# Lean attention: weighted sum moved to token-major 64×64 tiles, with the softmax denominator as an extra column of v and a transpose before the output projection

A Trainium2 kernel in Tile, reviewed for correctness before it was run.

## The reference

~~~python
import numpy as np
import jax
import jax.numpy as jnp
def _softmax(x, axis=-1):
    return jax.nn.softmax(x, axis=axis)
def _gelu(x):
    return jax.nn.gelu(x, approximate=True)
def _silu(x):
    return jax.nn.silu(x)
def _sigmoid(x):
    return jax.nn.sigmoid(x)
def _layernorm(x, axis=-1, eps=1e-5):
    m = jnp.mean(x, axis=axis, keepdims=True)
    v = jnp.var(x, axis=axis, keepdims=True)
    return (x - m) / jnp.sqrt(v + eps)
def _scatter_add(tgt, idx, src, axis=0):
    return tgt.at[idx].add(src)
def _segment_sum(src, seg, n):
    return jax.ops.segment_sum(src, seg, n)
kernel_name = 'mk_adj_preln_d4_adj_256_296781'
def setup_inputs(seed: int = 0):
    np.random.seed(seed)
    _w = jnp.asarray
    def _rec_inputs():
        import jax
        import jax.numpy as jnp
        _gk = jax.random.key(seed)
        x = -0.000929 + 1 * jax.random.normal(jax.random.fold_in(_gk, 1), (128, 64, 256), jnp.float32)
        _a = jax.random.bernoulli(jax.random.fold_in(_gk, 2), 0.125, (128, 64, 64))
        _a = jnp.logical_or(_a, jnp.swapaxes(_a, -1, -2))
        _a = jnp.logical_or(_a, jnp.eye(64, dtype=bool))
        _af = _a.astype(jnp.float32)
        adj = _af
        _nm = jnp.ones((128, 64), dtype=bool)
        nodemask = jnp.where(_nm, 1.0, 0.0).astype(jnp.float32)
        return x, adj, nodemask
    x, adj, nodemask = _rec_inputs()
    def _L0_gnn_setup():
        import jax, jax.numpy as jnp
        import numpy as np
        B, N = (1, 4096)
        D_IN, D_OUT, H = (256, 256, 8)
        HD = D_OUT // H
        NEG = -9000000000000000.0
        def _xavier(key, shape):
            lim = np.sqrt(6.0 / (shape[0] + shape[1])).astype(np.float32)
            return jax.random.uniform(key, shape, jnp.float32, -lim, lim)
        key = jax.random.key(seed)
        ks = jax.random.split(key, 8)
        x = jax.random.normal(ks[0], (B, N, D_IN), jnp.float32)
        adj = (jax.random.uniform(ks[1], (B, N, N)) < 0.05).astype(jnp.float32)
        idx = jnp.arange(N)
        adj = adj.at[:, idx, idx].set(1.0)
        Wq = _xavier(ks[2], (D_IN, D_OUT))
        bq = jnp.zeros((D_OUT,), jnp.float32)
        Wk = _xavier(ks[3], (D_IN, D_OUT))
        bk = jnp.zeros((D_OUT,), jnp.float32)
        Wv = _xavier(ks[4], (D_IN, D_OUT))
        bv = jnp.zeros((D_OUT,), jnp.float32)
        Wo = _xavier(ks[5], (D_OUT, D_OUT))
        bo = jnp.zeros((D_OUT,), jnp.float32)
        return dict(x=x, adj=adj, Wq=Wq, bq=bq, Wk=Wk, bk=bk, Wv=Wv, bv=bv, Wo=Wo, bo=bo)
    _L0_gnn_all = _L0_gnn_setup()
    _L0_gnn_in = {k: v for k, v in _L0_gnn_all.items() if k in ('Wq', 'bq', 'Wk', 'bk', 'Wv', 'bv', 'Wo', 'bo', )}
    del _L0_gnn_all
    def _L1_gnn_setup():
        import math
        import jax, jax.numpy as jnp
        import numpy as np
        HIDDEN = 256
        HEADS = 8
        HEAD_DIM = HIDDEN // HEADS
        key = jax.random.key(seed)
        ks = jax.random.split(key, 8)
        b, n = (2, 4096)
        node_state = jax.random.normal(ks[0], (b, n, HIDDEN), dtype=jnp.float32)
        adjacency = jax.random.uniform(ks[1], (b, n, n), dtype=jnp.float32)
        s = 1.0 / math.sqrt(HIDDEN)
        Wq = jax.random.uniform(ks[2], (HIDDEN, HIDDEN), jnp.float32, -s, s)
        Wk = jax.random.uniform(ks[3], (HIDDEN, HIDDEN), jnp.float32, -s, s)
        Wv = jax.random.uniform(ks[4], (HIDDEN, HIDDEN), jnp.float32, -s, s)
        Wo = jax.random.uniform(ks[5], (HIDDEN, HIDDEN), jnp.float32, -s, s)
        bo = jax.random.uniform(ks[6], (HIDDEN,), jnp.float32, -s, s)
        return {'node_state': node_state, 'adjacency': adjacency, 'Wq': Wq, 'Wk': Wk, 'Wv': Wv, 'Wo': Wo, 'bo': bo}
    _L1_gnn_all = _L1_gnn_setup()
    _L1_gnn_in = {k: v for k, v in _L1_gnn_all.items() if k in ('Wq', 'Wk', 'Wv', 'Wo', 'bo', )}
    del _L1_gnn_all
    def _L2_gnn_setup():
        import jax, jax.numpy as jnp
        import numpy as np
        B, N, D, C, L = (64, 512, 256, 256, 5)
        EDGE_P = 0.02
        def _gru_cell(m, h, w_ih, w_hh, b_ih, b_hh):
            gi = m @ w_ih.T + b_ih
            gh = h @ w_hh.T + b_hh
            i_r, i_z, i_n = jnp.split(gi, 3, axis=-1)
            h_r, h_z, h_n = jnp.split(gh, 3, axis=-1)
            r = jax.nn.sigmoid(i_r + h_r)
            z = jax.nn.sigmoid(i_z + h_z)
            n = jnp.tanh(i_n + r * h_n)
            return (1.0 - z) * n + z * h
        key = jax.random.key(seed)
        ks = jax.random.split(key, 8)
        x = jax.random.normal(ks[0], (B, N, D), dtype=jnp.float32)
        adj = (jax.random.uniform(ks[1], (B, N, N)) < EDGE_P).astype(jnp.float32)
        mask = jnp.ones((B, N), dtype=jnp.float32)
        s = 1.0 / np.sqrt(C).astype(np.float32)
        weight = jax.random.uniform(ks[2], (L, C, C), minval=-s, maxval=s, dtype=jnp.float32)
        w_ih = jax.random.uniform(ks[3], (3 * C, C), minval=-s, maxval=s, dtype=jnp.float32)
        w_hh = jax.random.uniform(ks[4], (3 * C, C), minval=-s, maxval=s, dtype=jnp.float32)
        b_ih = jax.random.uniform(ks[5], (3 * C,), minval=-s, maxval=s, dtype=jnp.float32)
        b_hh = jax.random.uniform(ks[6], (3 * C,), minval=-s, maxval=s, dtype=jnp.float32)
        return dict(x=x, adj=adj, mask=mask, weight=weight, w_ih=w_ih, w_hh=w_hh, b_ih=b_ih, b_hh=b_hh)
    _L2_gnn_all = _L2_gnn_setup()
    _L2_gnn_in = {k: v for k, v in _L2_gnn_all.items() if k in ('weight', 'w_ih', 'w_hh', 'b_ih', 'b_hh', )}
    del _L2_gnn_all
    def _L3_gnn_setup():
        import jax, jax.numpy as jnp
        import numpy as np
        B, N, D = (4, 4096, 256)
        DENSITY = 32.0 / N
        key = jax.random.key(seed)
        kx, ka, k1, k2, k3, k4 = jax.random.split(key, 6)
        x = jax.random.normal(kx, (B, N, D), dtype=jnp.float32)
        adj = (jax.random.uniform(ka, (B, N, N)) < DENSITY).astype(jnp.float32)
        scale = 0.02
        theta = scale * jax.random.normal(k1, (D, D), dtype=jnp.float32)
        W_h = scale * jax.random.normal(k2, (D, D), dtype=jnp.float32)
        W_t = scale * jax.random.normal(k3, (D, D), dtype=jnp.float32)
        b_t = scale * jax.random.normal(k4, (D,), dtype=jnp.float32)
        return {'x': x, 'adj': adj, 'theta': theta, 'W_h': W_h, 'W_t': W_t, 'b_t': b_t}
    _L3_gnn_all = _L3_gnn_setup()
    _L3_gnn_in = {k: v for k, v in _L3_gnn_all.items() if k in ('theta', 'W_h', 'W_t', 'b_t', )}
    del _L3_gnn_all
    return {
        "x": x,
        "adj": adj,
        "nodemask": nodemask,
        "L0_gnn_Wq": _L0_gnn_in["Wq"],
        "L0_gnn_bq": _L0_gnn_in["bq"],
        "L0_gnn_Wk": _L0_gnn_in["Wk"],
        "L0_gnn_bk": _L0_gnn_in["bk"],
        "L0_gnn_Wv": _L0_gnn_in["Wv"],
        "L0_gnn_bv": _L0_gnn_in["bv"],
        "L0_gnn_Wo": _L0_gnn_in["Wo"],
        "L0_gnn_bo": _L0_gnn_in["bo"],
        "L1_gnn_Wq": _L1_gnn_in["Wq"],
        "L1_gnn_Wk": _L1_gnn_in["Wk"],
        "L1_gnn_Wv": _L1_gnn_in["Wv"],
        "L1_gnn_Wo": _L1_gnn_in["Wo"],
        "L1_gnn_bo": _L1_gnn_in["bo"],
        "L2_gnn_weight": _L2_gnn_in["weight"],
        "L2_gnn_w_ih": _L2_gnn_in["w_ih"],
        "L2_gnn_w_hh": _L2_gnn_in["w_hh"],
        "L2_gnn_b_ih": _L2_gnn_in["b_ih"],
        "L2_gnn_b_hh": _L2_gnn_in["b_hh"],
        "L3_gnn_theta": _L3_gnn_in["theta"],
        "L3_gnn_W_h": _L3_gnn_in["W_h"],
        "L3_gnn_W_t": _L3_gnn_in["W_t"],
        "L3_gnn_b_t": _L3_gnn_in["b_t"],
    }
def reference(x, adj, nodemask, L0_gnn_Wq, L0_gnn_bq, L0_gnn_Wk, L0_gnn_bk, L0_gnn_Wv, L0_gnn_bv, L0_gnn_Wo, L0_gnn_bo, L1_gnn_Wq, L1_gnn_Wk, L1_gnn_Wv, L1_gnn_Wo, L1_gnn_bo, L2_gnn_weight, L2_gnn_w_ih, L2_gnn_w_hh, L2_gnn_b_ih, L2_gnn_b_hh, L3_gnn_theta, L3_gnn_W_h, L3_gnn_W_t, L3_gnn_b_t):
    import jax
    import jax.numpy as jnp
    def _L0_gnn_ref(x, adj, Wq, bq, Wk, bk, Wv, bv, Wo, bo):
        import jax, jax.numpy as jnp
        import numpy as np
        B, N = (1, 4096)
        D_IN, D_OUT, H = (256, 256, 8)
        HD = D_OUT // H
        NEG = -9000000000000000.0
        def _xavier(key, shape):
            lim = np.sqrt(6.0 / (shape[0] + shape[1])).astype(np.float32)
            return jax.random.uniform(key, shape, jnp.float32, -lim, lim)
        b, n, _ = x.shape
        def split_heads(t):
            return t.reshape(b, n, H, HD).transpose(0, 2, 1, 3)
        q = split_heads(x @ Wq + bq)
        k = split_heads(x @ Wk + bk)
        v = split_heads(x @ Wv + bv)
        scores = jnp.einsum('bhqd,bhkd->bhqk', q, k) / np.float32(np.sqrt(HD))
        scores = jnp.where(adj[:, None, :, :] > 0, scores, jnp.float32(NEG))
        attn = jax.nn.softmax(scores, axis=-1)
        out = jnp.einsum('bhqk,bhkd->bhqd', attn, v)
        out = out.transpose(0, 2, 1, 3).reshape(b, n, D_OUT)
        return out @ Wo + bo
    def _L1_gnn_ref(node_state, adjacency, Wq, Wk, Wv, Wo, bo):
        import math
        import jax, jax.numpy as jnp
        import numpy as np
        HIDDEN = 256
        HEADS = 8
        HEAD_DIM = HIDDEN // HEADS
        b, n, _ = node_state.shape
        def split_heads(x):
            return x.reshape(b, n, HEADS, HEAD_DIM).transpose(0, 2, 1, 3)
        q = split_heads(node_state @ Wq.T)
        k = split_heads(node_state @ Wk.T)
        v = split_heads(node_state @ Wv.T)
        scores = jnp.einsum('bhqd,bhkd->bhqk', q, k) / math.sqrt(HEAD_DIM)
        log_adj = jnp.log(adjacency + 1e-06)
        scores = scores + log_adj[:, None, :, :]
        attn = jax.nn.softmax(scores, axis=-1)
        out = jnp.einsum('bhqk,bhkd->bhqd', attn, v)
        out = out.transpose(0, 2, 1, 3).reshape(b, n, HIDDEN)
        return out @ Wo.T + bo
    def _L2_gnn_ref(x, adj, mask, weight, w_ih, w_hh, b_ih, b_hh):
        import jax, jax.numpy as jnp
        import numpy as np
        B, N, D, C, L = (64, 512, 256, 256, 5)
        EDGE_P = 0.02
        def _gru_cell(m, h, w_ih, w_hh, b_ih, b_hh):
            gi = m @ w_ih.T + b_ih
            gh = h @ w_hh.T + b_hh
            i_r, i_z, i_n = jnp.split(gi, 3, axis=-1)
            h_r, h_z, h_n = jnp.split(gh, 3, axis=-1)
            r = jax.nn.sigmoid(i_r + h_r)
            z = jax.nn.sigmoid(i_z + h_z)
            n = jnp.tanh(i_n + r * h_n)
            return (1.0 - z) * n + z * h
        A = (adj != 0).astype(x.dtype)
        h = x
        for l in range(weight.shape[0]):
            m = jnp.einsum('bnd,de->bne', h, weight[l])
            agg = jnp.einsum('bij,bid->bjd', A, m)
            h = _gru_cell(agg, h, w_ih, w_hh, b_ih, b_hh)
        return h * mask[..., None]
    def _L3_gnn_ref(x, adj, theta, W_h, W_t, b_t):
        import jax, jax.numpy as jnp
        import numpy as np
        B, N, D = (4, 4096, 256)
        DENSITY = 32.0 / N
        in_degrees = jnp.sum(jnp.abs(adj), axis=-1)
        norm = ((in_degrees + 1e-06) ** (-0.5))[..., None]
        f_hom = jnp.einsum('bnd,de->bne', x, theta) * norm
        f_hom = jnp.einsum('bnm,bmd->bnd', adj, f_hom) * norm
        f_het = jnp.einsum('bnd,de->bne', x, W_h)
        gate = jax.nn.sigmoid(jnp.einsum('bnd,de->bne', x, W_t) + b_t)
        out = gate * f_hom + (1.0 - gate) * f_het
        return jax.nn.elu(out)
    h = jnp.maximum(_layernorm(x, axis=-1), 0.0)
    x = x + _L0_gnn_ref(h, adj, L0_gnn_Wq, L0_gnn_bq, L0_gnn_Wk, L0_gnn_bk, L0_gnn_Wv, L0_gnn_bv, L0_gnn_Wo, L0_gnn_bo)
    h = jnp.maximum(_layernorm(x, axis=-1), 0.0)
    x = x + _L1_gnn_ref(h, adj, L1_gnn_Wq, L1_gnn_Wk, L1_gnn_Wv, L1_gnn_Wo, L1_gnn_bo)
    h = jnp.maximum(_layernorm(x, axis=-1), 0.0)
    x = x + _L2_gnn_ref(h, adj, nodemask, L2_gnn_weight, L2_gnn_w_ih, L2_gnn_w_hh, L2_gnn_b_ih, L2_gnn_b_hh)
    h = jnp.maximum(_layernorm(x, axis=-1), 0.0)
    x = x + _L3_gnn_ref(h, adj, L3_gnn_theta, L3_gnn_W_h, L3_gnn_W_t, L3_gnn_b_t)
    return x
~~~

## The kernel before

This version passed the check below.

Parts that the change does not touch are left out, as marked.

~~~python
import math
from contextlib import ExitStack, contextmanager
import concourse.bass as bass
import concourse.tile as tile
from concourse import mybir
from concourse.masks import make_identity
from concourse._compat import with_exitstack
F32 = mybir.dt.float32
AF = mybir.ActivationFunctionType
ALU = mybir.AluOpType
AX = mybir.AxisListType
P = 128
D = 256
NODES = 64
HEADS = 8
HD = 32
PAIRS = 4
TOK = PAIRS * P
HALF = TOK // 2
ADJ_GROUPS = 2
X_BUFS = 4
LAYERS = 5
EPS = 1e-5
NEG = -9000000000000000.0
AFTER = {"PE": 210, "DVE": 125, "ACT": 145, "POOL": 90, "SP": 2500}
TO_PE, TO_POOL = 120, 60
HOLD = {"DVE": 60, "POOL": 95}
GROUP = 157000
WIDE, T64, T32, TURN = range(4)
CHANGE = ((0, 95, 95, 0), (250, 30, 135, 200), (237, 135, 30, 187), (0, 95, 95, 0))
BESIDE = 0.45
ALONE = 0.15
TURNING = 0.25
AHEAD = 2.15
FRONT = 0.1
FRONT_LAST = 0.25
FRONT_SPAN = 0.95
BACK = -0.1
BACK_LAST = 0.35
BACK_SPAN = 0.65
STEP = 0.0
STEP_LAST = -0.1
STEP_SPAN = 0.5
LOCK = 0.3
BACK_END = 0.1
ENTRY = -0.05
FIRST = -1.2
FIRST_SPAN = 1.2
ORDER = (0, 0, 1, 0, 1, 0)
FUSE = -1.1
FUSE_SPAN = 0.25
WEIGH = (655, 1100)
MASK_UP = 2.0 ** 32
SUM_DOWN = 2.0 ** -42
WEIGH_UP = 2.0 ** 52
Y_DOWN = 2.0 ** -94
def mm(n, count=1):
    return count * 2 * max(n / 1.2 + 2.5, 112)
def dve(n, ptr=0):
    return n * 1.042 + 68 + 60 * ptr
def act(n, ptr=0):
    return n * 0.833 + 60 + 105 * ptr
def gps(n, two=True):
    return n * 1.9 + 330 if two else n * 1.1 + 200
class Val:
    def __init__(self, slots, name, shape):
        self.slots, self.name, self.shape = slots, name, shape
# ... lines 68 to 71 left out
class Slots:
    def __init__(self, pool, tag, n, in_order):
        self.pool, self.tag = pool, tag
        self.free = [(0.0, i) for i in range(n)]
        self.queue = [] if in_order else None
    def may(self, val):
        return self.queue is None or self.queue[0] is val
    def take(self, val):
        self.free.sort()
        _, val.slot = self.free.pop(0)
        if self.queue is not None:
            self.queue.pop(0)
        val.tile = self.pool.tile(val.shape, F32, tag=f"{self.tag}_{val.slot}", name=val.name)
class Op:
    __slots__ = ("eng", "cost", "lat", "fn", "key", "left", "users", "ready", "vals", "port", "mode", "leaves")
class Plan:
    def __init__(self):
        self.ops, self.at = [], 0.0
    @contextmanager
    def strand(self, base, span=1.0):
# ... lines 92 to 94 left out
        for op in self.ops[first:]:
            op.key = base + span * op.key / total
    def add(self, eng, cost, fn, reads=(), writes=(), lat=None, early=0.0, holds=(), port=False, mode=WIDE, leaves=None):
        op = Op()
        op.eng, op.cost, op.fn, op.users, op.ready = eng, cost, fn, [], 0.0
        op.lat = AFTER[eng] if lat is None else lat
        op.port, op.mode, op.leaves = port, mode, mode if leaves is None else leaves
        op.key = self.at - early
        if eng == "PE":
            self.at += cost
        deps, vals = set(), []
        items = [(False, r) for r in reads] + [(True, w) for w in writes]
        items = [(wr, it if isinstance(it, tuple) else (it, None)) for wr, it in items]
        for wr, (v, part) in items:
            if v not in vals:
                vals.append(v)
            for table in (v.writers, v.readers) if wr else (v.writers,):
                for k, ops in table.items():
                    if part is None or k is None or k == part:
                        deps.update(ops)
        for wr, (v, part) in items:
# ... lines 116 to 119 left out
            else:
                v.readers.setdefault(part, []).append(op)
        for v in holds:
            vals.append(v)
            for ops in v.readers.values():
                deps.update(ops)
# ... lines 126 to 140 left out
    @staticmethod
    def shift(last, mode, small):
        if mode in (T64, T32):
            return -BESIDE if last in (T64, T32) else ALONE if small < 2 else 0.0
# ... lines 145 to 212 left out
def gnn_stack_kernel(tc: tile.TileContext, a: dict, out: bass.AP):
    nc = tc.nc
    with tc.tile_pool(name="flag", bufs=1) as keep:
        flag = keep.tile([P, 1], mybir.dt.int32, name="flag")
# ... lines 217 to 221 left out
def network(ctx: ExitStack, tc: tile.TileContext, a: dict, out: bass.AP, flag):
# ... lines 223 to 232 left out
    work = ctx.enter_context(tc.tile_pool(name="work", bufs=1))
    dram = ctx.enter_context(tc.tile_pool(name="dram", bufs=1, space=bass.MemoryType.DRAM))
    psum = ctx.enter_context(tc.tile_pool(name="psum", bufs=1, space=bass.MemoryType.PSUM))
# ... lines 236 to 238 left out
    def new(tag, shape, n, name=None):
        if tag not in tags:
            home = psum if tag in ("a", "g") else dram if tag in ("gates", "kept") else work
            tags[tag] = Slots(home, tag, n, tag in ("g", "ht", "agg", "Ta", "Th", "gv", "qw", "hTQ", "qk", "kexp", "v"))
        return Val(tags[tag], name or tag, shape)
    def bank(name):
        return new("a", [P, 512], 4, name)
    def gate(name):
        return new("g", [P, TOK], 4, name)
    def pe(cost, fn, reads, writes, early=0.0, holds=(), mode=WIDE, leaves=None):
        plan.add("PE", cost, fn, reads, writes, early=early, holds=holds, mode=mode, leaves=leaves)
    def vec(cost, fn, reads, writes, early=0.0):
        plan.add("DVE", cost, fn, reads, writes, early=early)
    def vec2(cost, fn, reads, writes, early=0.0):
        plan.add("DVE", cost, fn, reads, writes, early=early, port=True)
    def sca(cost, fn, reads, writes, early=0.0):
        plan.add("ACT", cost, fn, reads, writes, early=early)
    def pool(cost, fn, reads, writes, early=0.0, port=1):
        plan.add("POOL", cost, fn, reads, writes, early=early, port=port)
    def dma(kb, fn, reads, writes, n=1):
# ... lines 259 to 261 left out
    def load_adj(i):
        t = new("adjq", [P, n_adj, NODES], 2, f"adjq{i}")
        dma(256, lambda: nc.sync.dma_start(t.tile, adj_t[:, i * n_adj : (i + 1) * n_adj, :]), [], [t])
        adj_vals[i] = [t, None]
    def log_adj(i):
        t = adj_vals[i][0]
        l = adj_vals[i][1] = new("ladj", [P, n_adj, NODES], 2, f"ladj{i}")
        sca(2600 + act(n_adj * NODES, 1),
            lambda: nc.scalar.activation(l.tile, t.tile, AF.Ln, bias=few[:, :1]), [t, (few, 0)], [l])
    def load_x(g):
        t = new("x", [P, PAIRS, D], X_BUFS, f"x{g}")
        x_vals[g] = t
        for half in range(2):
            p = slice(2 * half, 2 * half + 2)
            dma(256, lambda p=p: nc.sync.dma_start(
                t[:, p, :], x_t[:, g * PAIRS + p.start : g * PAIRS + p.stop, :]),
                [], [(t, p.start), (t, p.start + 1)])
    def filled(tag, shape, value, on_dve=False):
        t = new(tag, shape, 1)
        n = 1
        for s in shape[1:]:
            n *= s
        if on_dve:
            vec2(n * 0.55 + 75, lambda: nc.vector.memset(t.tile, value), [], [t])
        else:
            pool(n * 0.88 + 50, lambda: nc.gpsimd.memset(t.tile, value), [], [t])
        return t
    def load_w(name, cols):
# ... lines 290 to 292 left out
    def load_row(name):
        t = new(f"r_{name}", [P, D], 1)
        ap = a[name]
        dma(128, lambda: nc.sync.dma_start(
            t.tile, bass.AP(tensor=ap.tensor, offset=ap.offset, ap=[[0, P], [1, D]])), [], [t])
        return t
    with plan.strand(-3.0, 0.1):
        few = new("few", [P, 8 + PAIRS], 1)
        def fill(n, key, value, rows=slice(0, P)):
            pool(60, lambda: nc.gpsimd.memset(few[rows, n], value), [], [(few, key)])
        fill(slice(0, 1), 0, 1e-6)
        fill(slice(1, 1 + PAIRS), 1, -0.5)
        parity, k_bias = PAIRS + 1, PAIRS + 3
        parity_sum = PAIRS + 7
        fill(slice(parity_sum, parity_sum + 1), 4, 1.0)
        fill(slice(parity, parity + 2), 2, 0.0)
        for q in range(4):
            fill(slice(parity + q % 2, parity + q % 2 + 1), 2, 1.0, slice(q * HD, (q + 1) * HD))
        if lean:
            ones = new("ones", [P, HD], 1)
            pool(100, lambda: nc.gpsimd.memset(ones.tile, SUM_DOWN), [], [ones])
            sure = new("sure", [P, 2 * n_groups, 2, 2], 1)
        ident = new("ident", [P, P], 1)
        pool(600, lambda: make_identity(nc, ident.tile), [], [ident])
        warm = bank("warm")
        def turn_ident():
            for _ in range(20):
                nc.tensor.transpose(warm[:, :P], ident.tile, ident.tile)
        pe(4000, turn_ident, [ident], [warm])
        n_rows = 18 + n_pairs
        rows = new("f", [n_rows, P], 1, "rows")
        def fill_rows():
            r0 = 0
            for name in (*(f"L0_gnn_b{c}" for c in order_qkv[:2]), "L2_gnn_b_ih", "L2_gnn_b_hh", "L0_gnn_bv"):
                n = a[name].shape[0] // P
                nc.scalar.dma_start(rows.tile[r0 : r0 + n, :], a[name].rearrange("(r p) -> r p", p=P))
                r0 += n
            nc.scalar.dma_start(rows.tile[r0 : r0 + n_pairs, :],
                                nodemask.rearrange("(t a) n -> t (a n)", a=2))
        plan.add("ACT", 2600, fill_rows, [], [rows], lat=6200)
        load_x(0)
        first = [new("h", [P, 2, 2, D], 4, f"w_{n}") for n in ("qk0", "qk1", "v")]
# ... lines 335 to 342 left out
        def load_gw(l):
            t = new(("sg", "sg", "sn", "sn", "Th")[l], [P, 2, D], 2 if l < 4 else 1, f"gw_{l}")
            dma(256, lambda: nc.sync.dma_start(
                t.tile, a["L2_gnn_weight"][l].rearrange("(c p) e -> p c e", p=P)), [], [t])
            gw.append(t)
        load_gw(0)
        of_first[0].append(load_first(0, 2))
        w_ih = []
        for c, tag in enumerate(("ht", "agg")):
            t = new(tag, [P, 3 * D], 2 if tag == "ht" else 1, f"w_ih{c}")
            dma(384, lambda c=c, t=t: nc.sync.dma_start(
                t.tile, a["L2_gnn_w_ih"][c * P : (c + 1) * P, :]), [], [t])
            w_ih.append(t)
        attn = [(load_w("L0_gnn_Wo", D), load_row("L0_gnn_bo"))]
        for l in range(1, LAYERS):
            load_gw(l)
        load_x(1)
        of_first[1] = [load_first(1, i) for i in range(3)]
        attn.append((load_w("L1_gnn_Wo", D), load_row("L1_gnn_bo")))
        w_hh = new("w_hh", [P, 3, 7, P], 1)
        def load_hh():
# ... lines 364 to 368 left out
    with plan.strand(-0.99, 0.1):
        cols = new("cols", [P, n_rows], 1)
        pc = bank("pc")
        pe(120, lambda: nc.tensor.transpose(pc[:, :n_rows], rows.tile, ident[:n_rows, :n_rows]),
           [rows, ident], [pc])
        vec(200, lambda: nc.vector.tensor_copy(cols.tile, pc[:, :n_rows]), [pc], [cols])
        for c in range(2):
            vec(70, lambda c=c: nc.vector.tensor_scalar(
                few[:, k_bias + 2 * c : k_bias + 2 * c + 2], few[:, parity : parity + 2], cols[:, 2 + c : 3 + c],
                None, op0=ALU.mult), [(few, 2), cols], [(few, 3 + c)])
    with plan.strand(-0.9, 0.1):
        w_o, bo = attn[0]
        bvb = new("e", [P, 4, P], 4, "bvb") if lean else new("aT", [P, 4, P], 2, "bvb")
        pbo = bank("bvo")
        for c in range(2):
            vec(200, lambda c=c: nc.vector.tensor_copy(
                bvb[:, c, :], cols[:, 16 + c : 17 + c].to_broadcast([P, P])), [cols], [(bvb, c)])
            pe(mm(256), lambda c=c, w_o=w_o: nc.tensor.matmul(
                pbo[:, :D], bvb[:, c, :], w_o[:, c, :], start=c == 0, stop=c == 1),
                [(bvb, c), w_o], [pbo])
# ... lines 389 to 410 left out
    def transposed(dst, dst_at, src, src_at, name, on_act, writes, relu=False, early=0.0,
                   reads=None, width=HALF, by_graph=False):
        ps = bank(name)
        def turn():
            for i in range(4):
                to = ps[:, i * P : (i + 1) * P]
# ... lines 417 to 421 left out
        if on_act:
            sca(act(512), lambda: nc.scalar.activation(
                dst_at(), out_of(), AF.Relu if relu else AF.Copy), [ps], writes, early)
        elif relu:
            vec(dve(512), lambda: nc.vector.tensor_scalar(
# ... lines 427 to 429 left out
    def norm_relu_t(xt, half, dst, access, writes, name, by_token=None, by_graph=False, seen=None):
# ... lines 431 to 443 left out
        for i in range(2):
            p = 2 * half + i
            vec2(325, lambda p=p, i=i: nc.vector.tensor_scalar(
                xn[:, i, :], xt[:, p, :], mv_at()[:, i, 0:1], rstd[:, i : i + 1],
                op0=ALU.subtract, op1=ALU.mult), [(xt, p), mv_of(i), rstd], [(xn, i)])
        if by_token is not None:
            sca(act(512), lambda: nc.scalar.activation(
                by_token[:, 2 * half : 2 * half + 2, :], xn.tile, AF.Relu), [xn], [(by_token, half)])
        transposed(dst, access, xn, lambda i: xn[:, i % 2, (i // 2) * P : (i // 2 + 1) * P],
                   f"lnT_{name}", True, writes, relu=True, by_graph=by_graph)
    def normed(xt, half, name, by_graph=False):
        t = new("hT", [P, 2, HALF], 3, f"hT_{name}")
# ... lines 456 to 480 left out
    def weights_of(xt, layer, half, name):
        if (xt, layer) not in taken_in:
            blocks = taken_in[xt, layer] = {}
            for i in (1, 2, 5, 6, 3, 7, 4):
                t = blocks[i] = new("qw", [P, 3, P], 7, f"qw{i}_{name}")
                dma(192, lambda i=i, t=t: nc.sync.dma_start(t.tile, kept[layer, i].tile), [kept[layer, i]], [t])
        return taken_in[xt, layer] if not half else taken_in.pop((xt, layer))
    waiting = []
    def attend(layer, xt, half, bias, bias_at, name, plain):
        w_o, bo = attn[layer]
        biased = layer == 0
        pp = 2 * half
        hT = normed(xt, half, name, True)
        k_exp = new("kexp", [P, 2, 2, HALF], 1, f"kexp_{name}")
        qk = new("qk", [P, 2, 2, 2, P], 1, f"qk_{name}")
        v = new("v", [P, 2, D], 2, f"v_{name}")
        side = lambda c, gp: lambda: hT[:, c, gp * P : (gp + 1) * P]
        def spread(src, reads):
            for par in range(2):
                for c in range(2) if biased else [slice(0, 2)]:
                    dst = lambda c=c, par=par: k_exp[:, c, par, :].rearrange(
                        "p (g t) -> p g t" if biased else "p c (g t) -> p c g t", g=2)
                    at = k_bias + par + (2 * c if biased else 0)
                    sca(act(256, 2) if biased else act(512, 1), lambda dst=dst, c=c, par=par, at=at: nc.scalar.activation(
                        dst(), src(c), AF.Identity if biased else AF.Copy,
                        scale=few[:, parity + par : parity + par + 1],
                        **(dict(bias=few[:, at : at + 1]) if biased else {})),
                        [*reads, (few, 2)] + ([(few, 3 + c)] if biased else []), [(k_exp, (par, c if biased else 0))])
        def plainly():
            (tq, jq), (tk, jk), (tv, jv) = of_first[layer]
            def dense(ps, t, j, hold):
                for o in range(2):
                    for kc in range(2):
                        pe(mm(256), lambda o=o, kc=kc: nc.tensor.matmul(
                            ps[:, o * HALF : (o + 1) * HALF], t[:, j, kc, o * P : (o + 1) * P], hT[:, kc, :],
                            start=kc == 0, stop=kc == 1), [(t, j), hT], [ps], holds=[hold])
            pq, pk, pv = bank(f"q_{name}"), bank(f"k_{name}"), bank(f"v_{name}")
            split = lambda ps: ps.tile.rearrange("p (c g t) -> p c g t", c=2, g=2)
            dense(pq, tq, jq, qk)
            if biased:
                for c in range(2):
                    vec(dve(256, 1), lambda c=c: nc.vector.tensor_scalar(
                        qk[:, c, :, 0, :], split(pq)[:, c], cols[:, c : c + 1], None, op0=ALU.add),
                        [pq, cols], [(qk, (c, 0))])
            else:
                vec(dve(512), lambda: nc.vector.tensor_copy(qk[:, :, :, 0, :], split(pq)), [pq], [(qk, (0, 0))])
            dense(pk, tk, jk, k_exp)
            spread(lambda c: split(pk)[:, c], [pk])
            for gp in range(2):
                for kc in range(2):
                    pe(mm(256), lambda gp=gp, kc=kc: nc.tensor.matmul(
                        pv[:, gp * D : (gp + 1) * D], side(kc, gp)(), tv[:, jv, kc, :],
                        start=kc == 0, stop=kc == 1), [(tv, jv), hT], [pv], holds=[v])
            sca(act(512), lambda: nc.scalar.activation(
                v.tile, pv.tile.rearrange("p (g f) -> p g f", g=2), AF.Copy), [pv], [v])
        def by_seven():
            T = new("hTQ", [P, 4, P], 1, f"hTQ_{name}")
            for n, x, y, reads in ((0, side(0, 1), side(0, 0), []), (2, side(1, 1), side(0, 1), []),
                                   (1, side(1, 1), lambda: T[:, 0, :], [(T, 0)]),
                                   (3, side(1, 0), lambda: T[:, 1, :], [(T, 1)])):
                vec2(dve(128), lambda n=n, x=x, y=y: nc.vector.tensor_tensor(T[:, n, :], x(), y(), op=ALU.subtract),
                     [hT, *reads], [(T, n)])
            pb, pc = bank(f"qkvb_{name}"), bank(f"qkvc_{name}")
            blocks = weights_of(xt, layer, half, name)
            def product(i, bk, first=False):
                w = blocks[i]
                if i > 3:
                    t = (3, 0, 1, 2)[i - 4]
                    b, reads = (lambda: T[:, t, :]), [(T, t)]
                else:
                    b, reads = side(*((0, 0), (1, 0), (1, 1))[i - 1]), [hT]
                def go():
                    for j in range(3):
                        lhs, rhs = (w[:, j, :], b()) if j < 2 else (b(), w[:, j, :])
                        nc.tensor.matmul(bk[:, j * P : (j + 1) * P], lhs, rhs,
                                         start=first and j == 0, stop=True, skip_group_check=True)
                pe(3 * mm(128), go, [w, *reads], [bk], holds=[qk, v])
            part = lambda bk, lo=0, hi=3: bk[:, lo * P : hi * P].rearrange("p (j t) -> p j t", j=hi - lo)
            def keep(bk, nm, c):
                t = new("cp", [P, 4, P], 5, f"{nm}_{name}")
                if biased:
                    sca(act(128, 1), lambda: nc.scalar.activation(
                        t[:, 0, :], bk[:, :P], AF.Identity, bias=cols[:, c : c + 1]), [bk, cols], [(t, 0)])
                    sca(act(256), lambda: nc.scalar.activation(t[:, 1:3, :], part(bk, 1), AF.Copy), [bk], [(t, 1)])
                else:
                    sca(act(384), lambda: nc.scalar.activation(t[:, :3, :], part(bk), AF.Copy), [bk], [(t, 0), (t, 1)])
                return t
            def total(bk, t, c, gp):
                vec(dve(256), lambda: nc.vector.tensor_tensor(
                    qk[:, c, gp], part(bk, 0, 2), t[:, :2, :], op=ALU.add), [bk, (t, 0), (t, 1)], [(qk, (c, gp))])
                vec(dve(128), lambda: nc.vector.tensor_tensor(
                    v[:, gp, c * P : (c + 1) * P], bk[:, 2 * P : 3 * P], t[:, 2, :], op=ALU.add),
                    [bk, (t, 1)], [(v, (c, gp))])
            product(1, pb, True)
            product(2, pc, True)
            total(pc, keep(pb, "q1", 0), 0, 0)
            product(5, pc, True)
            p5 = keep(pc, "q5", 1)
            product(6, pb)
            u = keep(pb, "qu", 0)
            product(3, pc)
            total(pc, u, 0, 1)
            product(7, pb)
            total(pb, p5, 1, 1)
            product(4, pb)
            if biased:
                for j in range(2):
                    sca(act(128, 1 - j), lambda j=j: nc.scalar.activation(
                        qk[:, 1, 0, j, :], pb[:, j * P : (j + 1) * P], AF.Copy if j else AF.Identity,
                        **({} if j else dict(bias=cols[:, 1:2]))), [pb, cols], [(qk, (1, 0, j))])
            else:
                sca(act(256), lambda: nc.scalar.activation(qk[:, 1, 0], part(pb, 0, 2), AF.Copy), [pb], [(qk, (1, 0))])
            sca(act(128), lambda: nc.scalar.activation(v[:, 0, P:], pb[:, 2 * P : 3 * P], AF.Copy), [pb], [(v, (1, 0))])
            spread(lambda c: qk[:, c, :, 1, :], [qk])
        if plain:
            plainly()
        else:
            by_seven()
        pss = [bank(f"s_{name}_{i}") for i in range(2)]
        def scores():
            for i in range(2):
                for c in range(2):
                    for gp in range(2):
                        for rh in range(2):
                            s = slice(rh * 2 * HD, (rh + 1) * 2 * HD)
                            t0 = (2 * gp + i) * NODES
                            ps = pss[rh].tile.rearrange("p (h i k) -> p h i k", h=4, i=2)
                            to, at = (i, gp) if lean else (gp, i)
                            nc.tensor.matmul(ps[to * NODES : (to + 1) * NODES, 2 * c : 2 * c + 2, at, :],
                                             qk[s, c, gp, 0, i * NODES : (i + 1) * NODES],
                                             k_exp[s, c, :, t0 : t0 + NODES],
                                             start=True, stop=True)
        es = [new("e", [P, 4, 2 * NODES], 4 if lean else 3, f"e_{name}_{i}") for i in range(2)]
        if waiting:
            _, weigh_last, reads, po_last, oT_last, finish_last = waiting.pop()
            pe(WEIGH[lean], weigh_last, reads, po_last, holds=[oT_last], mode=T32)
            pe(860, scores, [qk, k_exp], pss, holds=es, mode=T64)
            finish_last()
        else:
            pe(860, scores, [qk, k_exp], pss, holds=es, mode=T64)
        pool(1225, lambda: nc.gpsimd.tensor_tensor(
            xt[:, pp : pp + 2, :], xt[:, pp : pp + 2, :], bo[:, None, :].to_broadcast([P, 2, D]),
            op=ALU.add), [(xt, pp), (xt, pp + 1), bo], [(xt, pp), (xt, pp + 1)])
        aTs = es if lean else []
        shape = [P, HEADS, NODES]
        for i in range(2):
            ps, e = pss[i], es[i]
            if lean:
                sca(act(512, 0.5), lambda ps=ps, e=e: nc.scalar.activation(
                    e.tile, ps.tile.rearrange("p (h k) -> p h k", h=4), AF.Exp, scale=scale), [ps], [e])
                pool(1000, lambda e=e: nc.gpsimd.tensor_tensor(
                    e.tile, e.tile, bias_at(pp)[:, None, :].to_broadcast([P, 4, 2 * NODES]), op=ALU.mult),
                    [e, bias], [e])
                continue
            m = new("smax", [P, HEADS], 3, f"smax_{name}_{i}")
            z = new("ssum", [P, HEADS], 3, f"ssum_{name}_{i}")
            vec(dve(512), lambda ps=ps, e=e: nc.vector.scalar_tensor_tensor(
                e.tile, ps.tile.rearrange("p (h k) -> p h k", h=4), scale,
                bias_at(pp)[:, None, :].to_broadcast([P, 4, 2 * NODES]), op0=ALU.mult, op1=ALU.add),
                [ps, bias], [e])
            e8 = lambda e=e: e.tile.rearrange("p h (i k) -> p (h i) k", i=2)
            vec(dve(512), lambda e8=e8, m=m: nc.vector.tensor_reduce(m.tile, e8(), axis=AX.X, op=ALU.max),
                [e], [m])
            vec2(dve(512), lambda e8=e8, m=m: nc.vector.tensor_tensor(
                e8(), e8(), m[:, :, None].to_broadcast(shape), op=ALU.subtract), [e, m], [e])
            sca(act(512, 0.5), lambda e=e: nc.scalar.activation(e.tile, e.tile, AF.Exp), [e], [e])
            vec(dve(512), lambda e8=e8, z=z: nc.vector.tensor_reduce(z.tile, e8(), axis=AX.X, op=ALU.add),
                [e], [z])
            vec(109, lambda z=z: nc.vector.reciprocal(z.tile, z.tile), [z], [z])
            pool(1000, lambda e8=e8, z=z: nc.gpsimd.tensor_tensor(
                e8(), e8(), z[:, :, None].to_broadcast(shape), op=ALU.mult), [e, z], [e])
            pa = bank(f"aT_{name}_{i}")
            def turn(e=e, pa=pa):
                for h in range(4):
                    nc.tensor.transpose(pa[:, h * P : (h + 1) * P], e[:, h, :], ident.tile)
            aT = new("aT", [P, 4, P], 2, f"aT_{name}_{i}")
            pe(437, turn, [e, ident], [pa], holds=[aT], mode=TURN)
            sca(act(512), lambda aT=aT, pa=pa: nc.scalar.activation(
                aT.tile, pa.tile.rearrange("p (hp t) -> p hp t", hp=4), AF.Copy), [pa], [aT])
            aTs.append(aT)
        po = [bank(f"o_{name}_{i}") for i in range(2)]
        def weigh():
            for gp in range(2):
                s = slice(gp * NODES, (gp + 1) * NODES)
                for c in range(2):
                    for q in range(4):
                        for i in range(2):
                            rows, h = slice(i * NODES, (i + 1) * NODES), 4 * c + q
                            o = po[i][:, :D].rearrange("p (c t) -> p c t", c=2)
                            nc.tensor.matmul(o[q * HD : (q + 1) * HD, c, s],
                                             v[rows, gp, h * HD : (h + 1) * HD],
                                             aTs[q // 2][rows, 2 * c + q % 2, s], start=True, stop=True)
            if not lean:
                return
            for q in range(4):
                for i in range(2):
                    rows = slice(i * NODES, (i + 1) * NODES)
                    nc.tensor.matmul(po[i][q * HD : (q + 1) * HD, D:], ones[rows, :],
                                     aTs[q // 2].tile.rearrange("p (c r) t -> p r c t", c=2)[rows, q % 2],
                                     start=True, stop=True)
        oT = new("oT", [P, 2, 2, P], 1, f"oT_{name}")
        def divide(i):
            rz = new("rz", [P, D], 2, f"rz_{name}_{i}")
            vec(dve(256) + 40, lambda: nc.vector.reciprocal(rz.tile, po[i][:, D:]), [po[i]], [rz])
            vec(dve(256), lambda: nc.vector.scalar_tensor_tensor(
                oT[:, i].rearrange("p c t -> p (c t)"), rz.tile, WEIGH_UP, po[i][:, :D], op0=ALU.mult, op1=ALU.mult),
                [po[i], rz], [(oT, i)])
        def finish():
            for i in range(2):
                if lean:
                    divide(i)
                    continue
                vec(dve(256), lambda i=i: nc.vector.tensor_copy(
                    oT[:, i], po[i][:, :D].rearrange("p (c t) -> p c t", c=2)), [po[i]], [(oT, i)])
            py = bank(f"y_{name}")
            for i in range(2):
                for c in range(2):
                    pe(mm(256), lambda i=i, c=c: nc.tensor.matmul(
                        py[:, i * D : (i + 1) * D], oT[:, i, c, :], w_o[:, c, :],
                        start=c == 0, stop=c == 1), [(oT, i), w_o], [py])
            vec(dve(512), lambda: nc.vector.scalar_tensor_tensor(
                xt[:, pp : pp + 2, :], py.tile.rearrange("p (t d) -> p t d", t=2), Y_DOWN if lean else 1.0,
                xt[:, pp : pp + 2, :], op0=ALU.mult, op1=ALU.add),
                [py, (xt, pp), (xt, pp + 1)], [(xt, pp), (xt, pp + 1)])
        waiting.append((xt, weigh, [v, *aTs], po, oT, finish))
    def flush(xt):
        if not waiting or waiting[-1][0] is not xt:
            return
        _, weigh, reads, po, oT, finish = waiting.pop()
        pe(WEIGH[lean], weigh, reads, po, holds=[oT], mode=T32)
        finish()
    def combine(part, at, s3=1, after=()):
        def one(dst, x, y, op):
            pool(955, lambda: nc.gpsimd.tensor_tensor(at(dst), at(x), at(y), op=op), [part, *after], [part])
        one(4, 1, 3, ALU.add)
        one(5, 4, 0, ALU.subtract)
        one(6, 2, 5, ALU.subtract)
        one(s3, 0, 1, ALU.subtract)
    made = []
    def fuse_weights(l):
        gv = new("gv", [P, 3, 7, P], 2, f"gv_{l}")
        ps = bank(f"wT_{l}")
        def turn(ps=ps):
            for kc in range(2):
                for ec in range(2):
                    nc.tensor.transpose(ps[:, ec * D + kc * P : ec * D + (kc + 1) * P],
                                        gw[l][:, kc, ec * P : (ec + 1) * P], ident.tile)
        wT = new("cp", [P, 2, D], 5, f"wT_{l}")
        pe(437, turn, [gw[l], ident], [ps], holds=[wT, gv], mode=TURN)
        sca(act(512), lambda ps=ps, wT=wT: nc.scalar.activation(
            wT.tile, ps.tile.rearrange("p (c e) -> p c e", c=2), AF.Copy), [ps], [wT])
        for mc in range(2):
            for g0, n in ((0, 2), (2, 1)):
                ps = gate(f"gv_{l}_{mc}_{g0}")
                for ec in range(2):
                    pe(mm(n * 256), lambda ec=ec, mc=mc, g0=g0, n=n, ps=ps, wT=wT: nc.tensor.matmul(
                        ps[:, : n * D], wT[:, ec, mc * P : (mc + 1) * P],
                        w_ih[ec][:, g0 * D : (g0 + n) * D],
                        start=ec == 0, stop=ec == 1), [wT, w_ih[ec]], [ps], holds=[gv])
                def put(copy, mc=mc, g0=g0, n=n, ps=ps):
                    copy(gv[:, g0 : g0 + n, 2 * mc : 2 * mc + 2, :],
# ... lines 742 to 744 left out
                else:
                    sca(act(n * 256), lambda put=put: put(
                        lambda d, s: nc.scalar.activation(d, s, AF.Copy)), [ps], [(gv, (mc, g0))])
        combine(gv, lambda b: gv[:, :, b, :])
        kept = new("gates", [P, 3, 7, P], LAYERS, f"gates_{l}")
        dma(1400, lambda: nc.sync.dma_start(kept.tile, gv.tile), [gv], [kept])
        made.append(kept)
    WEIGHTS = (None, 0, 2, 6, 3, 4, 5, 1)
    def gru(h, ht, A, name, last=False):
        def parts(v, keys):
            return [(v, k) for k in keys]
        def pre(src, tag, nm, part):
            T = new(tag, [P, 4, HALF], 1, f"{tag}_{nm}")
            lo, hi = slice(0, HALF), slice(HALF, TOK)
            def one(i, x, y, reads):
                pool(690, lambda: nc.gpsimd.tensor_tensor(T[:, i, :], x(), y(), op=ALU.subtract),
                     reads, [(T, i)])
            one(0, lambda: src[:, 0, hi], lambda: src[:, 0, lo], [(src, part(0, 1)), (src, part(0, 0))])
            one(2, lambda: src[:, 1, hi], lambda: src[:, 0, hi], [(src, part(1, 1)), (src, part(0, 1))])
            one(1, lambda: src[:, 1, hi], lambda: T[:, 0, :], [(src, part(1, 1)), (T, 0)])
            one(3, lambda: src[:, 1, lo], lambda: T[:, 1, :], [(src, part(1, 0)), (T, 1)])
            return T
        for l in range(LAYERS):
# ... lines 768 to 778 left out
            def product(i, bank_, gates, at, weights, b, first):
                rhs, reads = b
                n = WEIGHTS[i]
                def go():
                    for j, (g, col) in enumerate(gates):
                        nc.tensor.matmul(bank_[:, col * HALF : (col + 1) * HALF], at(g, n), rhs(),
                                         start=first and j == 0, stop=True, skip_group_check=True)
                pe(len(gates) * mm(256), go, [weights, reads], [bank_])
            RZ = ((0, 0), (1, 1))
# ... lines 788 to 907 left out
            def by_halves(lo, hi):
                def four(i, rz, n):
                    rz_h(i, rz, i == 5)
                    rz_a(i, rz)
# ... lines 912 to 975 left out
    def front(g):
# ... lines 977 to 1022 left out
        A = new("A", [P, PAIRS, NODES], 3, f"A_{g}")
# ... lines 1024 to 1031 left out
        ps = bank(f"adjT_{g}")
        def turn():
            for p in range(PAIRS):
                nc.tensor.transpose(ps[:, p * P : (p + 1) * P], blk[:, p, :], ident.tile)
# ... lines 1036 to 1066 left out
    def seven_products(hT, F, name):
        T = new("hTT", [P, 4, P], 1, f"hTT_{name}")
# ... lines 1069 to 1106 left out
    def back_half(g, xt, h, adjT, norm, half):
        ps = bank(f"hx_{g}_{half}")
        def turn():
            for i in range(2):
                for c in range(2):
# ... lines 1112 to 1122 left out
        F = [new("F" if g + 2 < n_groups or half else "h" if g + 2 == n_groups else ("kexp", "qk")[i], [P, 3, D], 2, f"F_{g}_{2 * half + i}") for i in range(2)]
# ... lines 1124 to 1229 left out
_T = ["L1_gnn_Wq", "L1_gnn_Wk", "L1_gnn_Wv", "L1_gnn_Wo", "L2_gnn_w_ih", "L2_gnn_w_hh"]
_INS = [
# ... lines 1232 to 1237 left out
def kernel(**inputs):
# ... lines 1239 to 1243 left out
    for name in _INS:
# ... lines 1245 to 1247 left out
        args[name] = nc.dram_tensor(
            f"in_{name}_dram", v.shape, mybir.dt.from_np(v.dtype), kind="ExternalInput").ap()
    shape = np.asarray(inputs["x"]).shape
    out = nc.dram_tensor("out_0_dram", shape, F32, kind="ExternalOutput").ap()
# ... lines 1252 to 1256 left out
~~~

## The change

The lean path stops spending separate ones-matmuls on the softmax denominator. Each head of `v` gains a 33rd column holding `SUM_DOWN`, so one matmul per head and graph, with the attention weights stationary, yields both the weighted values and their sum, with query tokens on partitions. The reciprocal then covers 8 columns instead of 256. Four PE transposes and two ScalarE copies bring the divided result back to the feature-major `oT` that the output projection reads. The non-lean path is meant to stay as it was.

~~~diff
--- before.py
+++ after.py
@@ -48,9 +48,9 @@
 FIRST_SPAN = 1.2
 ORDER = (0, 0, 1, 0, 1, 0)
 FUSE = -1.1
 FUSE_SPAN = 0.25
-WEIGH = (655, 1100)
+WEIGH = (655, 900)
 MASK_UP = 2.0 ** 32
 SUM_DOWN = 2.0 ** -42
 WEIGH_UP = 2.0 ** 52
 Y_DOWN = 2.0 ** -94
@@ -308,10 +308,8 @@
         fill(slice(parity, parity + 2), 2, 0.0)
         for q in range(4):
             fill(slice(parity + q % 2, parity + q % 2 + 1), 2, 1.0, slice(q * HD, (q + 1) * HD))
         if lean:
-            ones = new("ones", [P, HD], 1)
-            pool(100, lambda: nc.gpsimd.memset(ones.tile, SUM_DOWN), [], [ones])
             sure = new("sure", [P, 2 * n_groups, 2, 2], 1)
         ident = new("ident", [P, P], 1)
         pool(600, lambda: make_identity(nc, ident.tile), [], [ident])
         warm = bank("warm")
@@ -492,9 +490,17 @@
         pp = 2 * half
         hT = normed(xt, half, name, True)
         k_exp = new("kexp", [P, 2, 2, HALF], 1, f"kexp_{name}")
         qk = new("qk", [P, 2, 2, 2, P], 1, f"qk_{name}")
-        v = new("v", [P, 2, D], 2, f"v_{name}")
+        v = new("v", [P, 2, HEADS, HD + 1] if lean else [P, 2, D], 2, f"v_{name}")
+        if lean:
+            pool(100, lambda: nc.gpsimd.memset(v[:, :, :, HD:], SUM_DOWN), [], [(v, "one")])
+        def value(gp, c):
+            if lean:
+                return v[:, gp, 4 * c : 4 * c + 4, :HD]
+            return v[:, gp, c * P : (c + 1) * P]
+        def fitted(ap):
+            return ap.rearrange("p (h d) -> p h d", d=HD) if lean else ap
         side = lambda c, gp: lambda: hT[:, c, gp * P : (gp + 1) * P]
         def spread(src, reads):
             for par in range(2):
                 for c in range(2) if biased else [slice(0, 2)]:
@@ -530,10 +536,14 @@
                 for kc in range(2):
                     pe(mm(256), lambda gp=gp, kc=kc: nc.tensor.matmul(
                         pv[:, gp * D : (gp + 1) * D], side(kc, gp)(), tv[:, jv, kc, :],
                         start=kc == 0, stop=kc == 1), [(tv, jv), hT], [pv], holds=[v])
-            sca(act(512), lambda: nc.scalar.activation(
-                v.tile, pv.tile.rearrange("p (g f) -> p g f", g=2), AF.Copy), [pv], [v])
+            if lean:
+                sca(act(512), lambda: nc.scalar.activation(
+                    v[:, :, :, :HD], pv.tile.rearrange("p (g h d) -> p g h d", g=2, d=HD), AF.Copy), [pv], [(v, "all")])
+            else:
+                sca(act(512), lambda: nc.scalar.activation(
+                    v.tile, pv.tile.rearrange("p (g f) -> p g f", g=2), AF.Copy), [pv], [v])
         def by_seven():
             T = new("hTQ", [P, 4, P], 1, f"hTQ_{name}")
             for n, x, y, reads in ((0, side(0, 1), side(0, 0), []), (2, side(1, 1), side(0, 1), []),
                                    (1, side(1, 1), lambda: T[:, 0, :], [(T, 0)]),
@@ -568,9 +578,9 @@
             def total(bk, t, c, gp):
                 vec(dve(256), lambda: nc.vector.tensor_tensor(
                     qk[:, c, gp], part(bk, 0, 2), t[:, :2, :], op=ALU.add), [bk, (t, 0), (t, 1)], [(qk, (c, gp))])
                 vec(dve(128), lambda: nc.vector.tensor_tensor(
-                    v[:, gp, c * P : (c + 1) * P], bk[:, 2 * P : 3 * P], t[:, 2, :], op=ALU.add),
+                    value(gp, c), fitted(bk[:, 2 * P : 3 * P]), fitted(t[:, 2, :]), op=ALU.add),
                     [bk, (t, 1)], [(v, (c, gp))])
             product(1, pb, True)
             product(2, pc, True)
             total(pc, keep(pb, "q1", 0), 0, 0)
@@ -589,9 +599,9 @@
                         qk[:, 1, 0, j, :], pb[:, j * P : (j + 1) * P], AF.Copy if j else AF.Identity,
                         **({} if j else dict(bias=cols[:, 1:2]))), [pb, cols], [(qk, (1, 0, j))])
             else:
                 sca(act(256), lambda: nc.scalar.activation(qk[:, 1, 0], part(pb, 0, 2), AF.Copy), [pb], [(qk, (1, 0))])
-            sca(act(128), lambda: nc.scalar.activation(v[:, 0, P:], pb[:, 2 * P : 3 * P], AF.Copy), [pb], [(v, (1, 0))])
+            sca(act(128), lambda: nc.scalar.activation(value(0, 1), fitted(pb[:, 2 * P : 3 * P]), AF.Copy), [pb], [(v, (1, 0))])
             spread(lambda c: qk[:, c, :, 1, :], [qk])
         if plain:
             plainly()
         else:
@@ -612,9 +622,9 @@
                                              start=True, stop=True)
         es = [new("e", [P, 4, 2 * NODES], 4 if lean else 3, f"e_{name}_{i}") for i in range(2)]
         if waiting:
             _, weigh_last, reads, po_last, oT_last, finish_last = waiting.pop()
-            pe(WEIGH[lean], weigh_last, reads, po_last, holds=[oT_last], mode=T32)
+            pe(WEIGH[lean], weigh_last, reads, po_last, holds=oT_last, mode=T64 if lean else T32)
             pe(860, scores, [qk, k_exp], pss, holds=es, mode=T64)
             finish_last()
         else:
             pe(860, scores, [qk, k_exp], pss, holds=es, mode=T64)
@@ -661,38 +671,52 @@
         po = [bank(f"o_{name}_{i}") for i in range(2)]
         def weigh():
             for gp in range(2):
                 s = slice(gp * NODES, (gp + 1) * NODES)
-                for c in range(2):
-                    for q in range(4):
+                for q in range(4):
+                    for c in range(2):
                         for i in range(2):
                             rows, h = slice(i * NODES, (i + 1) * NODES), 4 * c + q
+                            if lean:
+                                at = (4 * gp + q) * (HD + 1)
+                                nc.tensor.matmul(po[i][c * NODES : (c + 1) * NODES, at : at + HD + 1],
+                                                 aTs[q // 2][rows, 2 * c + q % 2, s], v[rows, gp, h, :],
+                                                 start=True, stop=True)
+                                continue
                             o = po[i][:, :D].rearrange("p (c t) -> p c t", c=2)
                             nc.tensor.matmul(o[q * HD : (q + 1) * HD, c, s],
                                              v[rows, gp, h * HD : (h + 1) * HD],
                                              aTs[q // 2][rows, 2 * c + q % 2, s], start=True, stop=True)
-            if not lean:
-                return
-            for q in range(4):
+        oT = new("oT", [P, 2, 2, P], 1, f"oT_{name}")
+        os = [new("os", [P, HEADS, HD], 2, f"os_{name}_{i}") for i in range(2)] if lean else []
+        def divide():
+            for i in range(2):
+                rz = new("rz", [P, HEADS], 2, f"rz_{name}_{i}")
+                o = lambda i=i: po[i][:, : HEADS * (HD + 1)].rearrange("p (h d) -> p h d", d=HD + 1)
+                vec(109, lambda rz=rz, o=o: nc.vector.reciprocal(rz[:, :, None], o()[:, :, HD:]), [po[i]], [rz])
+                vec(dve(256), lambda i=i, rz=rz, o=o: nc.vector.scalar_tensor_tensor(
+                    os[i].tile, rz[:, :, None].to_broadcast([P, HEADS, HD]), WEIGH_UP, o()[:, :, :HD],
+                    op0=ALU.mult, op1=ALU.mult), [po[i], rz], [os[i]])
+            pa = bank(f"oT_{name}")
+            def turn():
+                for gp in range(2):
+                    for i in range(2):
+                        at = (2 * gp + i) * P
+                        nc.tensor.transpose(pa[:, at : at + P],
+                                            os[i][:, 4 * gp : 4 * gp + 4, :].rearrange("p h d -> p (h d)"), ident.tile)
+            pe(437, turn, [*os, ident], [pa], holds=[oT], mode=TURN)
+            for gp in range(2):
+                sca(act(256), lambda gp=gp: nc.scalar.activation(
+                    oT[:, gp].rearrange("p c (i n) -> p c i n", i=2),
+                    pa[:, gp * D : (gp + 1) * D].rearrange("p (i c n) -> p c i n", i=2, c=2), AF.Copy),
+                    [pa], [(oT, gp)])
+        def finish():
+            if lean:
+                divide()
+            else:
                 for i in range(2):
-                    rows = slice(i * NODES, (i + 1) * NODES)
-                    nc.tensor.matmul(po[i][q * HD : (q + 1) * HD, D:], ones[rows, :],
-                                     aTs[q // 2].tile.rearrange("p (c r) t -> p r c t", c=2)[rows, q % 2],
-                                     start=True, stop=True)
-        oT = new("oT", [P, 2, 2, P], 1, f"oT_{name}")
-        def divide(i):
-            rz = new("rz", [P, D], 2, f"rz_{name}_{i}")
-            vec(dve(256) + 40, lambda: nc.vector.reciprocal(rz.tile, po[i][:, D:]), [po[i]], [rz])
-            vec(dve(256), lambda: nc.vector.scalar_tensor_tensor(
-                oT[:, i].rearrange("p c t -> p (c t)"), rz.tile, WEIGH_UP, po[i][:, :D], op0=ALU.mult, op1=ALU.mult),
-                [po[i], rz], [(oT, i)])
-        def finish():
-            for i in range(2):
-                if lean:
-                    divide(i)
-                    continue
-                vec(dve(256), lambda i=i: nc.vector.tensor_copy(
-                    oT[:, i], po[i][:, :D].rearrange("p (c t) -> p c t", c=2)), [po[i]], [(oT, i)])
+                    vec(dve(256), lambda i=i: nc.vector.tensor_copy(
+                        oT[:, i], po[i][:, :D].rearrange("p (c t) -> p c t", c=2)), [po[i]], [(oT, i)])
             py = bank(f"y_{name}")
             for i in range(2):
                 for c in range(2):
                     pe(mm(256), lambda i=i, c=c: nc.tensor.matmul(
@@ -701,14 +725,14 @@
             vec(dve(512), lambda: nc.vector.scalar_tensor_tensor(
                 xt[:, pp : pp + 2, :], py.tile.rearrange("p (t d) -> p t d", t=2), Y_DOWN if lean else 1.0,
                 xt[:, pp : pp + 2, :], op0=ALU.mult, op1=ALU.add),
                 [py, (xt, pp), (xt, pp + 1)], [(xt, pp), (xt, pp + 1)])
-        waiting.append((xt, weigh, [v, *aTs], po, oT, finish))
+        waiting.append((xt, weigh, [v, *aTs], po, os or [oT], finish))
     def flush(xt):
         if not waiting or waiting[-1][0] is not xt:
             return
         _, weigh, reads, po, oT, finish = waiting.pop()
-        pe(WEIGH[lean], weigh, reads, po, holds=[oT], mode=T32)
+        pe(WEIGH[lean], weigh, reads, po, holds=oT, mode=T64 if lean else T32)
         finish()
     def combine(part, at, s3=1, after=()):
         def one(dst, x, y, op):
             pool(955, lambda: nc.gpsimd.tensor_tensor(at(dst), at(x), at(y), op=op), [part, *after], [part])
~~~

## The check

The check is the build for the chip, then a run in the instruction-level simulator with its race detector on. The run must end, and the outputs must be finite and agree with the reference within bounds. The ways it can end:

A. it passes
B. a data race: two accesses to the same memory (SBUF, PSUM or DRAM) that nothing orders, a PSUM bank conflict among them
C. a semaphore race: a wait that different increments can meet, or an increment or clear that is not ordered with a wait and can change what the wait sees
D. deadlock or hang: instructions wait on each other for ever, whether the build finds the cycle, the simulator stops, or the run times out
E. NaN or inf turns up in an output or on the way
F. wrong values: finite, but they differ from the reference by more than the check allows
G. a read of memory that was never written or still holds another tile's data, or an access out of bounds
H. the build refuses the kernel: no space, an operand or instruction that the hardware rules do not allow, or a check of the builder such as low-precision accumulation
I. the chip stops the program with an error

## The review, before the run

**Layout of `oT` (least trusted).** The two versions can be compared index by index, because `finish` still runs `py[:, i * D : (i + 1) * D], oT[:, i, c, :]` and adds `py` into `xt[:, pp : pp + 2, :]`.

- Call a graph (gp, i): its keys and values are rows `i*64..` of `v[:, gp]`, and its queries are columns `s = gp*64..` of `e`.
- Before, `po[i]` held (q d) on partitions and (c, gp n) on columns. `divide(i)` copied that to `oT[:, i]`, so `oT[qd, i, c, gp*64+n]`. `py` block i then had partitions (gp n), and graph (gp, i) was added to `xt[gp*64+n, pp+i]`. That version passed, so this is where the graph lives.
- The non-lean scores agree: `to, at = (gp, i)` puts (gp, query) on partitions and (i, key) on columns.
- Now `po[i][c*64+n, (4*gp+q)*33+d]` is divided into `os[i]`. Block gp is transposed to `pa[:, (2 * gp + i) * P ...]`, whose columns are (c n).
- The copy writes `oT[:, gp].rearrange("p c (i n) -> p c i n", i=2)`. That gives `oT[qd, gp, c, i*64+n]`.
- `finish` therefore adds graph (gp, i) to `xt[i*64+n, pp+gp]`.
- Graphs (0,0) and (1,1) land correctly. Graphs (0,1) and (1,0) swap their attention outputs, in every half of every group and in both attention layers.
- The destination should have been `oT[:, i, c, gp*64+n]`. Nothing in `finish` or the `xt` update was altered to compensate.

**Size of the error.** Half of the 128 graphs receive another graph's attention. Each row averages about 16 neighbours. A rough estimate for layer 0 is a graph-specific part near 0.15 and a swap difference near 0.2, against a residual of unit scale. The five GRU layers then work on the wrong states. All values stay finite, and this is far outside fp32 rounding.

**Checked and found safe**

- PSUM extent: the last column is 7*33+33 = 264 ≤ 512. `c` covers both partition halves and (gp, q) covers all eight blocks, so `divide` reads only written words.
- PSUM row tiles: the Trainium skill's PSUM page warns against two row tiles writing one bank and quadrant. Row tile i writes only `po[i]`, as before.
- Accumulation bits: each weigh matmul is its own group with `start=True, stop=True`. Later starts in the bank clear bits and leave the data.
- `v`: the memset of `v[:, :, :, HD:]` writes part "one". The value copies write "all" or the four (gp, c) parts, including `value(0, 1)`. `weigh` reads `v` whole, so it waits for all of them.
- Slots: `weigh` holds both `os` slots, and the transpose holds `oT` with its bank `pa`. `po` drains through DVE alone, `pa` through ACT alone, and neither needs another bank. The in-order `v` queue may be taken earlier by the memset, but an older `v` never waits for a newer one.
- Space: `os` adds 2 KiB per partition and `rz` gives back almost 2 KiB. The 128 B of `ones` offsets the growth of `v`. The net is tens of bytes.
- Heads: feature `c*128+q*32+d` matches `h = 4*c+q` and the rows of `w_o[:, c, :]`.
- Scale: 2^42 from the reciprocal times 2^52, undone by `Y_DOWN` 2^-94, as before. Sums come from the same `e`, so no new zero or overflow.
- Operands: the reciprocal is [P, 8, 1] to [P, 8, 1]. The multiply takes one PSUM input and one SBUF input. GpSimd touches only SBUF.
- Non-lean: `os or [oT]` gives `[oT]`, and only the order of the c and q loops changes.

Chances: A 4%, B 1%, C 1%, D 3%, E 1%, F 86%, G 1%, H 3%, I 0%.

Forecast: F

## The result

The version gave wrong values.

~~~text
output 0 (128, 64, 256): relative error 2.818e-01 (under 2e-2 is asked for); farthest at (73, 51, 84): 2.789353370666504 for -0.034599870443344116
~~~

## The repair

A later version passed the same check. Against the failing version:

~~~diff
--- before.py
+++ after.py
@@ -694,27 +694,27 @@
                 o = lambda i=i: po[i][:, : HEADS * (HD + 1)].rearrange("p (h d) -> p h d", d=HD + 1)
                 vec(109, lambda rz=rz, o=o: nc.vector.reciprocal(rz[:, :, None], o()[:, :, HD:]), [po[i]], [rz])
                 vec(dve(256), lambda i=i, rz=rz, o=o: nc.vector.scalar_tensor_tensor(
                     os[i].tile, rz[:, :, None].to_broadcast([P, HEADS, HD]), WEIGH_UP, o()[:, :, :HD],
                     op0=ALU.mult, op1=ALU.mult), [po[i], rz], [os[i]])
             pa = bank(f"oT_{name}")
             def turn():
                 for gp in range(2):
                     for i in range(2):
-                        at = (2 * gp + i) * P
+                        at = (2 * i + gp) * P
                         nc.tensor.transpose(pa[:, at : at + P],
                                             os[i][:, 4 * gp : 4 * gp + 4, :].rearrange("p h d -> p (h d)"), ident.tile)
             pe(437, turn, [*os, ident], [pa], holds=[oT], mode=TURN)
-            for gp in range(2):
-                sca(act(256), lambda gp=gp: nc.scalar.activation(
-                    oT[:, gp].rearrange("p c (i n) -> p c i n", i=2),
-                    pa[:, gp * D : (gp + 1) * D].rearrange("p (i c n) -> p c i n", i=2, c=2), AF.Copy),
-                    [pa], [(oT, gp)])
+            for i in range(2):
+                sca(act(256), lambda i=i: nc.scalar.activation(
+                    oT[:, i].rearrange("p c (g n) -> p c g n", g=2),
+                    pa[:, i * D : (i + 1) * D].rearrange("p (g c n) -> p c g n", g=2, c=2), AF.Copy),
+                    [pa], [(oT, i)])
         def finish():
             if lean:
                 divide()
             else:
                 for i in range(2):
                     vec(dve(256), lambda i=i: nc.vector.tensor_copy(
                         oT[:, i], po[i][:, :D].rearrange("p (c t) -> p c t", c=2)), [po[i]], [(oT, i)])
             py = bank(f"y_{name}")
             for i in range(2):
~~~

## Which parts matter

Each of these was run through the same check:

- only the part of the repair at lines 703 to 703 (from `at = (2 * gp + i) * P`) of the failing version: passed the check
- only the part of the repair at lines 707 to 711 (from `for gp in range(2):`) of the failing version: gave wrong values, as before

## Why

The fault is a swap of two indices between the transpose and the output projection, on the lean path only. Call a graph (gp, i): its keys and values are rows `i*64..` of `v[:, gp]`, and its queries are columns `gp*64..` of the weights in `e`.

The projection in `finish` did not change. It runs `py[:, i * D : (i + 1) * D], oT[:, i, c, :], w_o[:, c, :]`, so the second index of `oT` chooses the block of `xt` (`pp` or `pp + 1`), and its last index becomes the partition. The version that passed wrote `oT[:, i]` from `po[i][:, :D]`, whose columns were (c, `gp*64 + n`). Graph (gp, i) therefore has to stand at `oT[:, i, c, gp*64 + n]`.

The failing version transposes block gp of `os[i]` to `at = (2 * gp + i) * P`. The four blocks of `pa` then hold, in order, the graphs (0,0), (0,1), (1,0) and (1,1). The copy fills `oT[:, gp]` from columns `gp * D : (gp + 1) * D` and sends block i of those to `i*64 + n`. Graph (gp, i) lands at `oT[:, gp, c, i*64 + n]`.

Graphs (0,0) and (1,1) are right. Graph (0,1) gets the attention output of (1,0), and the other way round. `divide` does not depend on the layer, so every half of every group has the swap in both attention layers. All numbers stay finite, which fits the relative error of 2.818e-01.

The farthest element, (73, 51, 84), agrees with this. If `x_t` pairs graphs as `nodemask.rearrange("(t a) n -> t (a n)", a=2)` does, graph 73 is t = 36, a = 1. That is block 0 of its group, so gp = 1 and i = 0, one of the swapped pair; its partner is graph 74. The definition of `x_t` is left out above, so this is only consistent.

Line 703 is the cure. With `at = (2 * i + gp) * P` the block order is (0,0), (1,0), (0,1), (1,1), again written (gp, i). The unchanged copy takes the two blocks of i = 0 into `oT[:, 0]`, with gp inside, as `finish` expects. That line alone passed. It corrects the values rather than silencing the check.

Lines 707 to 711 only rename: loop variable gp becomes i, and the inner i becomes g. Columns, destinations and the part key, 0 or 1, are the same. Run alone they gave wrong values as before, which must be so.

The wider `v`, the `os` tiles, the new denominators and the scale factors are all still in the version that passes, so they play no part in the failure. How much of the error each layer adds is not settled. An alternative that keeps line 703 as the failing version has it and changes the copy to read the i blocks with stride would need different slices; not run.

## On a chip

Yes: the swap lies in the column offsets and access patterns of ordered transposes and copies, so a chip would make the same swap, and nothing in the swap itself raises an error. This rests on the code; no chip run is shown.

## The review in hindsight

The review was right. What decided it was following one graph (gp, i) from `po` through `pa` and `oT` to `xt` and comparing the end with the version that passed. That gave "`finish` therefore adds graph (gp, i) to `xt[i*64+n, pp+gp]`" and the swap of (0,1) with (1,0).

It also checked that `finish` had not been altered to compensate, which closed the other way out. It named the destination as the thing to correct; the repair reached the same layout by moving the source blocks in `pa` instead.

One weak point is the size of the error: "a graph-specific part near 0.15 and a swap difference near 0.2" was not worked out from the code. The result, 2.818e-01 where under 2e-2 is asked for, shows that the error was large enough for the forecast to hold.

## What to carry to other kernels

When a transpose or a repacking step is put between a producer and an unchanged consumer, write out one element's full index at each stage and compare the last one with the layout the old producer gave. Two axes of equal length, here gp and i, both 2, can be exchanged with every shape, bound and dependency still correct, so a check of shapes, bounds or ordering does not show it. Renaming loop variables on the consuming copy changes nothing; look at which block number is written and which is read.
